# A change to a kernel

A Trainium2 kernel in Tile for eight cores. Each change is traced through the code before it is run; then its result is given, and at the end why.

## The inputs

From the reference program:

~~~python
kernel_name = 'mk_audio_tower_d1_tok_audfeat1024_r4_b118d9'
~~~

The reference program's inputs, by name, type and shape, before any split over the cores:

~~~text
x: bfloat16 [64, 80, 125]
L0_tok_W: bfloat16 [640, 256]
L0_tok_b: bfloat16 [256]
L0_tok_gamma: bfloat16 [256]
L0_tok_beta: bfloat16 [256]
L0_attn_w_q: bfloat16 [256, 256]
L0_attn_w_k: bfloat16 [256, 256]
L0_attn_w_v: bfloat16 [256, 256]
L0_attn_w_o: bfloat16 [256, 256]
L0_ffn_gate_w: bfloat16 [8, 256]
L0_ffn_gate_b: bfloat16 [8]
L0_ffn_w1: bfloat16 [8, 256, 1024]
L0_ffn_b1: bfloat16 [8, 1024]
L0_ffn_w2: bfloat16 [8, 1024, 256]
L0_ffn_b2: bfloat16 [8, 256]
~~~

## The kernel

This version passes the check below. Lines that stand in the diff are not repeated here, as marked.

~~~python
import numpy as np
import concourse.bass as bass
# ... lines 3 to 8 stand in the diff
AX = mybir.AxisListType
ET = mybir.EngineType
P = 128
D = 256
NE = 8
H = 1024
NB = 4
# ... lines 16 to 21 stand in the diff
def _blocks():
    c = np.zeros((P, P), np.float32)
    for p in range(P):
        for q in range(P):
# ... lines 26 to 31 stand in the diff
        self.ops = []
        self.writer = {}
        self.readers = {}
    def add(self, eng, dur, rd, wr, fn, pr):
        i = len(self.ops)
        deps = set()
        for k in rd:
            if k in self.writer:
                deps.add(self.writer[k])
        for k in wr:
            if k in self.writer:
                deps.add(self.writer[k])
            deps |= self.readers.get(k, set())
        for k in rd:
            self.readers.setdefault(k, set()).add(i)
        for k in wr:
            self.writer[k] = i
            self.readers[k] = set()
        deps.discard(i)
        self.ops.append((eng, dur, deps, fn, pr))
    def order(self, slack=150.0):
        n = len(self.ops)
        left = [len(o[2]) for o in self.ops]
        users = [[] for _ in range(n)]
        for i, o in enumerate(self.ops):
            for d in o[2]:
                users[d].append(i)
        ready = [0.0] * n
        free = {}
        cand = {i for i in range(n) if left[i] == 0}
        out = []
        while cand:
            best = None
            for e in {self.ops[i][0] for i in cand}:
                cs = [(max(free.get(e, 0.0), ready[i]), i) for i in cand if self.ops[i][0] == e]
                t0 = min(cs)[0]
                pr, t, i = min((self.ops[i][4], t, i) for t, i in cs if t <= t0 + slack)
                if best is None or t < best[0]:
                    best = (t, i)
            t, i = best
            eng, dur = self.ops[i][0], self.ops[i][1]
            cand.discard(i)
            end = t + dur
            free[eng] = end
            out.append((t, i))
            for u in users[i]:
                ready[u] = max(ready[u], end + self.LAT.get(eng, 130.0))
                left[u] -= 1
                if left[u] == 0:
                    cand.add(u)
        return [i for _, i in sorted(out)]
def kernel(tc, ins, outs):
    nc = tc.nc
    out = outs[0]
# ... lines 86 to 92 stand in the diff
    ):
# ... lines 94 to 107 stand in the diff
        V.memset(epst[:], EPS)
        lqt = sb([P, 1], F32, "lqt")
        V.memset(lqt[:], LQ)
        wt = sb([80, 8, D], BF16, "wt")
# ... lines 112 to 124 stand in the diff
        with tc.manual_schedule(engines={ET.SP, ET.Activation, ET.Pool}):
            for c in range(2):
                SP.dma_start(xs[c][:, 0:NB, 0:125], ins["x"][c * NB:(c + 1) * NB].rearrange("b m t -> m b t"))
            A.dma_start(wt[:], ins["L0_tok_W"].rearrange("(m f) d -> m f d", f=8))
            A.dma_start(brow[:], ins["L0_tok_b"][None, :])
            A.dma_start(hct[:], half[:, :])
            G.dma_start(gam[:], ins["L0_tok_gamma"][None, :].broadcast_to([P, D]))
# ... lines 132 to 138 stand in the diff
            SP.dma_start(blk[:], blkf[:, :])
            SP.dma_start(idf[:], eyef[:, :])
            for e in range(NE):
                SP.dma_start(w1s[e][:], ins["L0_ffn_w1"][e].rearrange("(k p) h -> p k h", p=P))
# ... lines 143 to 148 stand in the diff
        rw = sb([P, 4], F32, "rw")
        qks = sb([P, 1], F32, "qks")
# ... lines 151 to 157 stand in the diff
        tl = {}
        W, C0, C1 = 1, 0, 2
        tags = {}
        def pst(shape, dt, tag, key):
            tl[key] = ps.tile(list(shape), dt, tag=tag, name=key)
# ... lines 163 to 172 stand in the diff
            vm = sb([P, NB, 16, 17], BF16, f"vm{c}")
            G.memset(vm[:].rearrange("p b h d -> p (b h d)"), 0.0)
            for b in range(NB):
                G.memset(vm[32 * b:32 * b + S, b, :, 16:17], 1.0)
            vms.append(vm)
# ... lines 178 to 187 stand in the diff
            plan.add("V", 1, [], ["tok"], lambda: None, W)
            junk = [sb([P, 2, D], BF16, f"junk{i}") for i in range(2)]
            plan.add("V", 5000, [], ["asum1"], lambda: V.tensor_reduce(
                asum[:, 1:2], wall[1][:], AX.XY, ALU.add, apply_absolute_value=True), -1)
            plan.add("A", 4500, [], ["asum0"], lambda: A.activation(
# ... lines 193 to 200 stand in the diff
            plan.add("T", 250, [f"asum{i}" for i in range(4)], ["mm3"], f, -1)
            plan.add("V", 70, ["mm3"], ["wm"], lambda: V.tensor_scalar(
                wm[:], tl["psm"][:], 1.0 / (D * D), 1e-5, ALU.mult, ALU.max), -1)
            plan.add("V", 95, ["wm"], ["rw"], lambda: V.reciprocal(rw[:], wm[:]), -1)
            plan.add("G", 235, ["wm"], ["qks"], lambda: G.tensor_scalar(
                qks[:], wm[:, 0:1], wm[:, 1:2], 0.25, ALU.mult, ALU.mult), W)
            plan.add("G", 230, [], ["idb"], lambda: G.tensor_copy(idb[:], idh), W)
            for n, i in enumerate((1, 0, 2, 3)):
                u = sb([P, 2, D], FP16, f"u{i}")
                ter = sb([P, 2, D], FP16, f"ter{i}")
                if i == 0:
                    plan.add("A", 613, ["rw"], [f"u{i}"], lambda u=u, i=i: A.activation(
                        u[:], wall[i][:], ACT.Copy, bias=RMAGIC, scale=rw[:, i:i + 1]), W)
                else:
                    E, en, du = (V, "V", 263) if i == 1 else (G, "G", 660)
                    plan.add(en, du, ["rw"], [f"u{i}"], lambda u=u, i=i, E=E: E.tensor_scalar(
                        u[:], wall[i][:], rw[:, i:i + 1], RMAGIC, ALU.mult, ALU.add), W)
                plan.add("V", 202, [f"u{i}"], [f"ter{i}"], lambda u=u, ter=ter: V.tensor_scalar(
                    ter[:], u[:], RMAGIC - 1.0, RMAGIC + 1.0, ALU.max, ALU.min), W)
                def f(ter=ter, i=i):
                    pt = pst([P, 2, D], FP16, "mm3", f"pt{i}")
                    for k in range(2):
                        for o in range(2):
                            T.transpose(pt[:, k, o * P:(o + 1) * P], ter[:, o, k * P:(k + 1) * P], idh)
                plan.add("T", 430, [f"ter{i}"], ["mm3"], f, W)
                if i == 1:
                    for y in range(2):
                        plan.add("A", 264, ["mm3"], [f"wk2{y}"], lambda y=y: A.activation(
                            wk2[y][:].rearrange("p k (x y d) -> p y (k x) d", y=2, d=16)[:, y],
                            tl["pt1"][:].rearrange("p k (x y d) -> p y (k x) d", y=2, d=16)[:, y],
                            ACT.Copy, bias=-RMAGIC), W)
                else:
                    plan.add("A", 478, ["mm3"], [f"wT{i}"], lambda i=i: A.activation(
                        wT[i][:], tl[f"pt{i}"][:], ACT.Copy, bias=-RMAGIC), W)
            def f():
                pg = pst([P, 2, NE], BF16, "mm3", "pg")
                for k in range(2):
# ... lines 238 to 248 stand in the diff
            def nm(b):
                return f"{b}_{c}"
            def o(eng, dur, rd, wr, fn):
# ... lines 252 to 258 stand in the diff
            def small(name, n=1, dt=F32):
                return t([P, n], dt, name)
            def stats(src, srck, rdk, nmv, dur=335):
                st, mv = small("st" + nmv, 6), small(nmv, 2)
                o("V", dur, [rdk], ["st" + nmv], lambda: V.bn_stats(st[:], src()))
                o("V", 75, ["st" + nmv], [nmv], lambda: V.bn_aggr(mv[:], st[:]))
                return mv
            def lnv(name, src, rdk, scale=1.0):
                l = small(name)
                o("A", 188, [rdk], [name], lambda: A.activation(l[:], src(), ACT.Ln, bias=epst[:], scale=scale))
                return l
            def expv(name, l, lk, scale, bias=None, biask=None):
                r = small(name)
                o("A", 188 if biask else 94, [lk] + ([biask] if biask else []), [name], lambda: A.activation(
                    r[:], l[:], ACT.Exp, scale=scale, bias=0.0 if bias is None else bias[:]))
                return r
            def quant(sfx, cen, ck, cmk, flk, s1k):
                m, qs, dq = small("m" + sfx), small("qs" + sfx), small("dq" + sfx)
                cm, fl, s1 = tl[nm(cmk)], tl[nm(flk)], tl[nm(s1k)]
                o("V", 130, [cmk, flk], ["m" + sfx], lambda: V.tensor_scalar(
                    m[:], cm[:], 1.0 / 127.0, fl[:], ALU.mult, ALU.max))
                o("V", 75, ["m" + sfx], ["qs" + sfx], lambda: V.reciprocal(qs[:], m[:]))
                o("G", 233, ["m" + sfx, s1k], ["dq" + sfx], lambda: G.tensor_scalar(
                    dq[:], m[:], s1[:], 1.0, ALU.mult, ALU.mult))
                qi, y = t([P, D], FP16, "qi" + sfx), t([P, D], BF16, "y" + sfx)
                o("V", 263, ["qs" + sfx, ck], ["qi" + sfx], lambda: V.tensor_scalar(
                    qi[:], cen[:], qs[:], RMAGIC, ALU.mult, ALU.add))
                o("V", 196, ["qi" + sfx, "dq" + sfx], ["y" + sfx], lambda: V.tensor_scalar(
                    y[:], qi[:], RMAGIC, dq[:], ALU.subtract, ALU.mult))
                return y
            def tpose(y, yk, dst, dk):
                def f():
                    pt = pst([P, 2, P], BF16, mmA, nm("ptp"))
                    for k in range(2):
                        T.transpose(pt[:, k], y[:, k * P:(k + 1) * P], idb[:])
                o("T", 220, [yk, "idb"], [mmA], f)
                o("A", 264, [mmA], [dk], lambda: A.copy(dst, tl[nm("ptp")][:]))
            def f():
                p0 = pst([P, D], F32, mmA, nm("p0"))
                for f_ in range(8):
# ... lines 299 to 305 stand in the diff
                t0[:], tl[nm("p0")][:], mv[:, 0:1], gam[:], ALU.subtract, ALU.mult))
            l0 = lnv("l0", lambda: mv[:, 1:2], "mv0")
            r0 = expv("r0", l0, "l0", -0.5)
            h = t([P, D], F32, "h")
            o("V", 396, ["t0", "r0"], ["h"], lambda: V.scalar_tensor_tensor(
                h[:], t0[:], r0[:], bet[:], ALU.mult, ALU.add))
            mv2 = stats(lambda: h[:], None, "h", "mv2")
            l1 = lnv("l1", lambda: mv2[:, 1:2], "mv2")
            rr = expv("rr", l1, "l1", -1.0)
            cen = t([P, D], F32, "cen")
            o("V", 263, ["h", "mv2"], ["cen"], lambda: V.tensor_scalar(cen[:], h[:], mv2[:, 0:1], None, ALU.subtract))
            cmax = small("cmax")
            rat = small("rat", 1, FP16)
            o("V", 130, ["mv2", "rr"], ["rat"], lambda: V.tensor_scalar(rat[:], mv2[:, 1:2], rr[:], None, ALU.mult))
            o("V", 335, ["cen"], ["cmax"], lambda: V.tensor_reduce(
                cmax[:], cen[:], AX.X, ALU.max, apply_absolute_value=True))
            def f():
                pv = pst([P, 1], F32, mmA, nm("pv"))
                T.matmul(pv[:], blh, rat[:], start=True, stop=True)
            o("T", 60, ["rat"], [mmA], f)
            hb_, hn_ = small("hb"), small("hn")
            o("G", 151, ["l1"], ["hb"], lambda: G.tensor_scalar(hb_[:], l1[:], 0.5, LQ, ALU.mult, ALU.add))
            o("G", 151, ["l1"], ["hn"], lambda: G.tensor_scalar(hn_[:], l1[:], -0.5, 0.0, ALU.mult, ALU.add))
            l2 = lnv("l2", lambda: tl[nm("pv")][:], mmA, 1.0 / S)
            expv("fl", l2, "l2", 0.5, hb_, "hb")
            expv("s1", l2, "l2", -0.5, hn_, "hn")
            y = quant("a", cen, "cen", "cmax", "fl", "s1")
            yT = t([P, 2, P], BF16, "yT")
            tpose(y, "ya", yT[:], "yT")
            kt = [t([P, 2, P], BF16, f"kt{i}") for i in range(2)]
            qt = t([P, 2, P], BF16, "qt")
            def proj(p, w):
# ... lines 338 to 354 stand in the diff
                    T.matmul(pvv[:], yT[:, k], wT[2][:, k], start=(k == 0), stop=(k == 1))
            o("T", 430, ["yT", "wT2"], [mmA], f)
            vm = vms[c]
            def f():
                sc = tl[nm("sc")]
                for i in range(2):
                    for b in range(NB):
                        for j in range(2):
                            for g in range(4):
                                T.matmul(
                                    sc[32 * b:32 * b + 32, g, j * 60 + i * S:j * 60 + i * S + S],
                                    qt[32 * g:32 * g + 32, j, 32 * b:32 * b + 32],
                                    kt[i][32 * g:32 * g + 32, j, 32 * b:32 * b + S],
                                    start=True, stop=True, tile_position=(32 * g, 32 * b),
                                )
            o("T", 600, ["kt0", "kt1", "qt"], ["sc"], f)
            def sv():
                return tl[nm("sc")][:, :, 0:120].rearrange("p g (x k) -> p g x k", k=S)
            mx = t([P, 4, 4], F32, "mx")
# ... lines 374 to 399 stand in the diff
            o("V", 335, [mmB, "ri"], ["o"], lambda: V.tensor_tensor(
                oo[:].rearrange("p (h d) -> p h d", h=16), tl[nm("po")][:, :, 0:16],
                ri[:].unsqueeze(2).broadcast_to([P, 16, 16]), ALU.mult))
            me = stats(lambda: oo[:], None, "o", "me")
            o("V", 190, ["me"], ["me"], lambda: V.tensor_scalar(
                me[:, 1:2], me[:, 0:1], me[:, 0:1], me[:, 1:2], ALU.mult, ALU.add))
            def f():
                pvo = pst([P, 2], F32, mmA, nm("pvo"))
                T.matmul(pvo[:], blk[:], me[:], start=True, stop=True)
            o("T", 120, ["me"], [mmA], f)
            ceno, cmo = t([P, D], F32, "ceno"), small("cmo")
            nm2, vbt = small("nm2"), small("vbt")
            o("V", 126, [mmA], ["nm2"], lambda: V.tensor_scalar(
                nm2[:], tl[nm("pvo")][:, 0:1], tl[nm("pvo")][:, 0:1], None, ALU.mult))
            o("V", 126, [mmA, "nm2"], ["vbt"], lambda: V.tensor_scalar(
                vbt[:], tl[nm("pvo")][:, 1:2], nm2[:], 0.0, ALU.subtract, ALU.max))
            o("V", 263, ["o", mmA], ["ceno"], lambda: V.tensor_scalar(
                ceno[:], oo[:], tl[nm("pvo")][:, 0:1], None, ALU.subtract))
            o("V", 335, ["ceno"], ["cmo"], lambda: V.tensor_reduce(
                cmo[:], ceno[:], AX.X, ALU.max, apply_absolute_value=True))
            l3 = lnv("l3", lambda: vbt[:], "vbt")
            expv("flo", l3, "l3", 0.5, lqt, "lqt")
            expv("s1o", l3, "l3", -0.5)
            yo = quant("o", ceno, "ceno", "cmo", "flo", "s1o")
            yTo = t([P, 2, P], BF16, "yTo")
            tpose(yo, "yo", yTo[:], "yTo")
            def f():
                pw = pst([P, D], F32, mmB, nm("pw"))
                for k in range(2):
                    T.matmul(pw[:], yTo[:, k], wT[3][:, k], start=(k == 0), stop=(k == 1))
            o("T", 430, ["yTo", "wT3"], [mmB], f)
            h2 = t([P, D], F32, "h2")
            o("V", 396, [mmB, "wm", "h"], ["h2"], lambda: V.scalar_tensor_tensor(
                h2[:], tl[nm("pw")][:], wm[:, 3:4], h[:], ALU.mult, ALU.add))
            mv3 = stats(lambda: h2[:], None, "h2", "mv3")
            l4 = lnv("l4", lambda: mv3[:, 1:2], "mv3")
            r3 = expv("r3", l4, "l4", -0.5)
            xn = t([P, D], BF16, "xn")
            o("V", 323, ["h2", "mv3", "r3"], ["xn"], lambda: V.tensor_scalar(
                xn[:], h2[:], mv3[:, 0:1], r3[:], ALU.subtract, ALU.mult))
            tpose(xn, "xn", xnT[:, :, c], "xnT")
            def f():
                pl = pst([P, NE], F32, mmB, nm("pl"))
                T.matmul(pl[:], ones[:], gb[:], start=True, stop=False)
# ... lines 444 to 531 stand in the diff
        with tc.manual_schedule(engines={ET.PE, ET.Activation, ET.DVE, ET.Pool}):
            for i in plan.order():
                plan.ops[i][3]()
        pools["cm"].__exit__(None, None, None)
        every = sb([P, 8, 2 * D], BF16, "every")
        with tc.collective(replica_groups=[list(range(8))], shared_outs=[every[:]], sems=1) as cc:
            (recv,) = cc.sems
            inc = cc.remote_dma_broadcast_einops(every[:], mine[:].rearrange("p c d -> p (c d)"),
                                                 remote_sem=recv, repeat="R p f -> S p R f")
            cc.wait_inc(recv, inc, acquire=[every[:]])
        ov = out.rearrange("(r c b) q d -> b q r c d", r=8, c=2)
        for b in range(NB):
            eng = SP if b % 2 == 0 else A
            eng.dma_start(ov[b], every[32 * b:32 * b + S].rearrange("q r (c d) -> q r c d", c=2))
~~~

## The check

Each version is built for the chip and then run in the instruction-level simulator with its race detector on. The run must end, and the outputs must be finite and agree with the reference within bounds. A version can fail by a data race, a semaphore race, a deadlock, NaN or inf, wrong values, a read of memory that it has not written, or a refusal by the build. The simulator fills memory that was never written with NaN and refuses most reads of bytes that still belong to an earlier tile. Tile gives a tile its slot at its first write; tiles of one tag take their slots in the order in which the code first writes them, while other ready work may be reordered; a deadlock over slots is found when the kernel is built.

## Change 1, to the kernel above

~~~diff
--- before.py
+++ after.py
@@ -3,6 +3,7 @@
 from concourse import mybir
 F32 = mybir.dt.float32
 BF16 = mybir.dt.bfloat16
+I32 = mybir.dt.int32
 FP16 = mybir.dt.float16
 ALU = mybir.AluOpType
 ACT = mybir.ActivationFunctionType
@@ -16,6 +17,7 @@
 S = 30
 EPS = 1e-5
 RMAGIC = 1536.0
+NS = NB * S
 LQ = float(np.log(1e-5 / 127.0))
 def input_shard_spec():
     return {"x": (("core_a", "core_b", "hbm"), None, None)}
@@ -26,6 +28,12 @@
             if p // 32 == q // 32 and p % 32 < S:
                 c[p, q] = 1.0
     return c
+def _half():
+    tri = np.triu(np.ones((P, P)))
+    iota = np.broadcast_to(np.arange(1, NS + 1), (P, NS))
+    valid = (np.arange(P) % 32 < S)[:, None]
+    one = np.ones((P, 1))
+    return np.concatenate([_blocks(), np.eye(P), tri, iota, valid, one], axis=1).astype(np.float16)
 class Plan:
     LAT = {"T": 200}
     def __init__(self):
@@ -86,7 +94,7 @@
     V, A, G, T, SP = nc.vector, nc.scalar, nc.gpsimd, nc.tensor, nc.sync
     blkf = nc.inline_tensor(_blocks() / S, "blkf")
     eyef = nc.inline_tensor(np.eye(P, dtype=np.float32), "eyef")
-    half = nc.inline_tensor(np.concatenate([_blocks(), np.eye(P)], axis=1).astype(np.float16), "half")
+    half = nc.inline_tensor(_half(), "half")
     with (
         tc.sbuf_pool(name="cst", bufs=1) as cst,
         tc.psum_pool(name="ps", bufs=1) as ps,
@@ -94,14 +102,14 @@
         def sb(shape, dt, name):
             return cst.tile(list(shape), dt, name=name)
         A.preload_act_table_set("natural_log_exp_and_others")
+        warm = sb([P, 512], BF16, "warm")
+        V.memset(warm[:], 0.0)
         xs = [sb([80, NB + 1, 128], BF16, f"x{c}") for c in range(2)]
         for c in range(2):
             V.memset(xs[c][:, 0:NB, 125:128], 0.0)
             V.memset(xs[c][:, NB, 0:8], 0.0)
         ones = sb([1, P], BF16, "ones")
         V.memset(ones[:], 1.0)
-        warm = sb([P, 512], BF16, "warm")
-        V.memset(warm[:], 0.0)
         onesf = sb([P, P], F32, "onesf")
         V.memset(onesf[:], 1.0)
         epst = sb([P, 1], F32, "epst")
@@ -112,13 +120,14 @@
         brow = sb([1, D], BF16, "brow")
         blk = sb([P, P], F32, "blk")
         idf = sb([P, P], F32, "idf")
-        hct = sb([P, 2 * P], FP16, "hct")
+        hct = sb([P, 3 * P + NS + 2], FP16, "hct")
         gam = sb([P, D], BF16, "gam")
         bet = sb([P, D], BF16, "bet")
         wall = [sb([P, 2, D], BF16, f"wall{i}") for i in range(4)]
         gw = sb([NE, D], BF16, "gw")
         gb = sb([1, NE], BF16, "gb")
-        b1r = sb([64, P], BF16, "b1r")
+        b1r = sb([P, P], BF16, "b1r")
+        G.memset(b1r[64:P], 0.0)
         b2r = sb([NE, D], BF16, "b2r")
         w1s = [sb([P, 2, H], BF16, f"w1_{e}") for e in range(NE)]
         w2s = [sb([P, 8, D], BF16, f"w2_{e}") for e in range(NE)]
@@ -132,7 +141,7 @@
             G.dma_start(bet[:], ins["L0_tok_beta"][None, :].broadcast_to([P, D]))
             for i, n in ((1, "k"), (0, "q"), (2, "v"), (3, "o")):
                 SP.dma_start(wall[i][:], ins[f"L0_attn_w_{n}"].rearrange("(o p) i -> p o i", p=P))
-            SP.dma_start(b1r[:], ins["L0_ffn_b1"].rearrange("e (m p) -> (e m) p", p=P))
+            SP.dma_start(b1r[0:64], ins["L0_ffn_b1"].rearrange("e (m p) -> (e m) p", p=P))
             SP.dma_start(gw[:], ins["L0_ffn_gate_w"][:, :])
             SP.dma_start(gb[:], ins["L0_ffn_gate_b"][None, :])
             SP.dma_start(b2r[:], ins["L0_ffn_b2"][:, :])
@@ -143,6 +152,11 @@
                 SP.dma_start(w2s[e][:], ins["L0_ffn_w2"][e].rearrange("(m p) o -> p m o", p=P))
         blh = hct[:, 0:P]
         idh = hct[:, P:2 * P]
+        tri = hct[:, 2 * P:3 * P]
+        iota = hct[:, 3 * P:3 * P + NS]
+        valid = hct[:, 3 * P + NS:3 * P + NS + 1]
+        oneh = hct[:, 3 * P + NS + 1:3 * P + NS + 2]
+        vld = sb([P, 1], F32, "vld")
         idb = sb([P, P], BF16, "idb")
         asum = sb([P, 4], F32, "asum")
         wm = sb([P, 4], F32, "wm")
@@ -151,7 +165,6 @@
         wT = [sb([P, 2, D], BF16, f"wT{i}") for i in range(4)]
         wk2 = [sb([P, 2, D], BF16, f"wk2{i}") for i in range(2)]
         gwT = sb([P, 2, NE], BF16, "gwT")
-        b1T = sb([P, 64], F32, "b1T")
         xnT = sb([P, 2, 2, P], BF16, "xnT")
         mine = sb([P, 2, D], BF16, "mine")
         plan = Plan()
@@ -163,10 +176,10 @@
             return tl[key]
         def start():
             pw_ = ps.tile([P, 512], F32, tag="mm3", name="warmps")
-            for _ in range(7):
+            for _ in range(8):
                 T.matmul(pw_[:], warm[:, 0:P], warm[:], start=True, stop=True)
-        plan.add("T", 3000, [], ["mm3"], start, -1)
-        vms, subs, hbufs = [], [], []
+        plan.add("T", 3600, [], ["mm3"], start, -1)
+        vms, subs = [], []
         for i in range(2):
             G.memset(wk2[i][:].rearrange("p a b -> p (a b)"), 0.0)
         for c in range(2):
@@ -178,10 +191,6 @@
             s_ = sb([P, 4, 4, 32], FP16, f"sub{c}")
             G.memset(s_[:, :, :, S:32], 0.0)
             subs.append(s_)
-        for i in range(4):
-            hb = sb([P, 8, 4, 32], BF16, f"hb{i}")
-            G.memset(hb[:].rearrange("p a b c -> p (a b) c")[:, :, S:32], 0.0)
-            hbufs.append(hb)
         def weights():
             def w_(eng, dur, rd, wr, pr=W):
                 return lambda fn: plan.add(eng, dur, rd, wr, fn, pr)
@@ -193,8 +202,8 @@
                 junk[0][:], wall[0][:], ACT.Abs, accum_out=asum[:, 0:1]), -1)
             plan.add("A", 620, [], ["asum2"], lambda: A.activation(
                 junk[1][:], wall[2][:], ACT.Abs, accum_out=asum[:, 2:3]), -1)
-            plan.add("V", 1100, [], ["asum3"], lambda: V.tensor_reduce(
-                asum[:, 3:4], wall[3][:], AX.XY, ALU.add, apply_absolute_value=True), -1)
+            plan.add("A", 620, [], ["asum3"], lambda: A.activation(
+                junk[0][:], wall[3][:], ACT.Abs, accum_out=asum[:, 3:4]), -1)
             def f():
                 p = pst([P, 4], F32, "mm3", "psm")
                 T.matmul(p[:], onesf[:], asum[:], start=True, stop=True)
@@ -238,11 +247,7 @@
                     T.transpose(pg[:, k], gw[:, k * P:(k + 1) * P], idb[:NE, :NE])
             plan.add("T", 150, ["idb"], ["mm3"], f, W)
             plan.add("A", 64, ["mm3"], ["gwT"], lambda: A.copy(gwT[:], tl["pg"][:]), W)
-            def f():
-                pb = pst([P, 64], BF16, "mm3", "pb")
-                T.transpose(pb[:], b1r[:], idb[:64, :64])
-            plan.add("T", 150, ["idb"], ["mm3"], f, W)
-            plan.add("A", 104, ["mm3"], ["b1T"], lambda: A.copy(b1T[:], tl["pb"][:]), W)
+            plan.add("G", 100, [], ["vld"], lambda: G.tensor_copy(vld[:], valid), W)
         def chunk(c):
             mmA, mmB = f"mm{c}", f"mm{c + 2}"
             n_ = [0]
@@ -252,7 +257,7 @@
                 plan.add(eng, dur, [r if r in GL else nm(r) for r in rd], [w if w in GL else nm(w) for w in wr], fn,
                          (0 if c == 0 else 2))
             GL = {"mm0", "mm1", "mm2", "mm3", "sc", "wk20", "wk21", "wT0", "wT2", "wT3", "wm", "qks", "idb", "gwT",
-                  "tok"}
+                  "vld"}
             def t(shape, dt, name):
                 tl[nm(name)] = sb(shape, dt, nm(name))
                 return tl[nm(name)]
@@ -299,7 +304,7 @@
                     lh = xs[c][:].rearrange("m b t -> m (b t)")[:, f_:f_ + 512:4]
                     T.matmul(p0[:], lh, wt[:, f_], start=(f_ == 0), stop=False)
                 T.matmul(p0[:], ones[:], brow[:], start=False, stop=True)
-            o("T", 1950 if c else 2500, [], [mmA], f)
+            o("T", 1100, [], [mmA], f)
             mv = stats(lambda: tl[nm("p0")][:], None, mmA, "mv0")
             t0 = t([P, D], F32, "t0")
             o("V", 396, [mmA, "mv0"], ["t0"], lambda: V.scalar_tensor_tensor(
@@ -338,17 +343,17 @@
                 for j in range(2):
                     for k in range(2):
                         T.matmul(p[:, j], w[:, k, j * P:(j + 1) * P], yT[:, k], start=(k == 0), stop=(k == 1))
-            o("T", 430, ["yT", "wk20"], [mmA], lambda: proj(pst([P, 2, P], F32, mmA, nm("pk0")), wk2[0]))
-            o("T", 430, ["yT", "wk21"], [mmB], lambda: proj(pst([P, 2, P], F32, mmB, nm("pk1")), wk2[1]))
-            o("A", 264, [mmA], ["kt0"], lambda: A.copy(kt[0][:], tl[nm("pk0")][:]))
-            o("V", 331, [mmB], ["kt1"], lambda: V.tensor_copy(kt[1][:], tl[nm("pk1")][:]))
             def f():
                 sc = psc.tile([P, 4, 512], F32, tag="sc", name=nm("sc"))
                 tl[nm("sc")] = sc
                 proj(sc[:, 3, 256:512].rearrange("p (j t) -> p j t", j=2), wT[0])
             o("T", 430, ["yT", "wT0"], ["sc"], f)
+            o("T", 430, ["yT", "wk20"], [mmA], lambda: proj(pst([P, 2, P], F32, mmA, nm("pk0")), wk2[0]))
+            o("T", 430, ["yT", "wk21"], [mmB], lambda: proj(pst([P, 2, P], F32, mmB, nm("pk1")), wk2[1]))
             o("A", 264, ["sc"], ["qt"], lambda: A.copy(
                 qt[:], tl[nm("sc")][:, 3, 256:512].rearrange("p (j t) -> p j t", j=2)))
+            o("V", 331, [mmA], ["kt0"], lambda: V.tensor_copy(kt[0][:], tl[nm("pk0")][:]))
+            o("A", 264, [mmB], ["kt1"], lambda: A.copy(kt[1][:], tl[nm("pk1")][:]))
             def f():
                 pvv = pst([P, D], F32, mmA, nm("pvv"))
                 for k in range(2):
@@ -374,26 +379,34 @@
             sub = subs[c]
             pe = t([P, 16 * 32], BF16, "pe")
             pT = t([P, 16, 32], BF16, "pT")
-            o("V", 565, ["sc"], ["mx"], lambda: V.tensor_reduce(mx[:], sv(), AX.X, ALU.max))
-            o("V", 569, ["sc", "mx"], ["sub"], lambda: V.tensor_tensor(
-                sub[:, :, :, 0:S], sv(), mx[:].unsqueeze(3).broadcast_to([P, 4, 4, S]), ALU.subtract))
-            o("A", 613, ["sub", "qks"], ["pe"], lambda: A.activation(
-                pe[:], sub[:].rearrange("p g x k -> p (g x k)"), ACT.Exp, scale=qks[:]))
+            for g in range(2):
+                gs = slice(2 * g, 2 * g + 2)
+                o("V", 310, ["sc"], [f"mx{g}"], lambda gs=gs: V.tensor_reduce(mx[:, gs], sv()[:, gs], AX.X, ALU.max))
+            for g in range(2):
+                gs = slice(2 * g, 2 * g + 2)
+                o("V", 313, ["sc", f"mx{g}"], [f"sub{g}"], lambda gs=gs: V.tensor_tensor(
+                    sub[:, gs, :, 0:S], sv()[:, gs], mx[:, gs].unsqueeze(3).broadcast_to([P, 2, 4, S]), ALU.subtract))
+                o("A", 350, [f"sub{g}", "qks"], [f"pe{g}"], lambda g=g, gs=gs: A.activation(
+                    pe[:, 256 * g:256 * g + 256], sub[:, gs].rearrange("p g x k -> p (g x k)"), ACT.Exp, scale=qks[:]))
             for b in range(NB):
                 o("A", 358, [mmA, "wm"], [f"vm{b}"], lambda b=b: A.activation(
                     vm[32 * b:32 * b + S, b, :, 0:16],
                     tl[nm("pvv")][32 * b:32 * b + S].rearrange("p (h d) -> p h d", h=16),
                     ACT.Copy, scale=wm[32 * b:32 * b + S, 2:3]))
-            o("V", 602, ["pe"], ["pT"], lambda: V.transpose(pT[:].rearrange("p h k -> p (h k)"), pe[:]))
-            def f():
-                po = pst([P, 16, 17], F32, mmB, nm("po"))
-                for sl in range(16):
-                    g, j, i = sl // 4, (sl // 2) % 2, sl % 2
-                    hh = j * 8 + g * 2 + i
-                    for b in range(NB):
-                        T.matmul(po[32 * b:32 * b + 32, hh], pT[:, sl], vm[:, b, hh],
-                                 start=True, stop=True, tile_position=(0, 32 * b))
-            o("T", 500, ["pT"] + [f"vm{b}" for b in range(NB)], [mmB], f)
+            for g in range(2):
+                o("V", 335, [f"pe{g}"], [f"pT{g}"], lambda g=g: V.transpose(
+                    pT[:, 8 * g:8 * g + 8].rearrange("p h k -> p (h k)"), pe[:, 256 * g:256 * g + 256]))
+                def f(g_=g):
+                    if g_ == 0:
+                        pst([P, 16, 17], F32, mmB, nm("po"))
+                    po = tl[nm("po")]
+                    for sl in range(8 * g_, 8 * g_ + 8):
+                        g, j, i = sl // 4, (sl // 2) % 2, sl % 2
+                        hh = j * 8 + g * 2 + i
+                        for b in range(NB):
+                            T.matmul(po[32 * b:32 * b + 32, hh], pT[:, sl], vm[:, b, hh],
+                                     start=True, stop=True, tile_position=(0, 32 * b))
+                o("T", 260, [f"pT{g}"] + [f"vm{b}" for b in range(NB)], [mmB], f)
             ri = small("ri", 16)
             o("V", 165, [mmB], ["ri"], lambda: V.reciprocal(ri[:], tl[nm("po")][:, :, 16]))
             oo = t([P, D], F32, "o")
@@ -444,88 +457,194 @@
                 for k in range(2):
                     T.matmul(pl[:], xnT[:, k, c], gwT[:, k], start=False, stop=(k == 1))
             o("T", 100, ["xnT", "gwT"], [mmB], f)
-            m8, nm_, ex, es, er, mk = (small("m8", 8), small("nmx"), small("ex", NE), small("es"), small("er"),
-                                       small("mk", NE))
+            m8, nm_, ex, es, er, g1 = (small("m8", 8), small("nmx"), small("ex", NE), small("es"), small("er"),
+                                       small("g1", NE))
+            mk = small("mk", NE, FP16)
             gt = t([P, NE], F32, "gt")
+            gtb = t([P, NE], BF16, "gtb")
             gT = t([NE, P], BF16, "gT")
-            ac = t([P, D], F32, "acc")
+            posm = small("posm", NE)
+            cnt = t([1, NE], I32, "cnt")
+            sel = t([P, NE, NS], BF16, "sel")
+            selT = t([NS, NE, P], BF16, "selT")
+            gsl = t([NS, NE], F32, "gsl")
             o("V", 73, [mmB], ["m8"], lambda: V.max(m8[:], tl[nm("pl")][:]))
+            o("V", 194, [mmB, "m8", "vld"], ["mk"], lambda: V.tensor_scalar(
+                mk[:], tl[nm("pl")][:], m8[:, 1:2], vld[:], ALU.is_ge, ALU.mult))
             o("G", 151, ["m8"], ["nmx"], lambda: G.tensor_scalar(nm_[:], m8[:, 0:1], -1.0, 0.0, ALU.mult, ALU.add))
             o("A", 245, [mmB, "nmx"], ["ex"], lambda: A.activation(
                 ex[:], tl[nm("pl")][:], ACT.Exp, bias=nm_[:], accum_out=es[:]))
+            def f():
+                pc = pst([1, NE], F32, mmA, nm("pc"))
+                T.matmul(pc[:], oneh, mk[:], start=True, stop=True)
+            o("T", 60, ["mk"], [mmA], f)
+            def f():
+                pp = pst([P, NE], F32, mmB, nm("pp"))
+                T.matmul(pp[:], tri, mk[:], start=True, stop=True)
+            o("T", 60, ["mk"], [mmB], f)
+            o("V", 70, [mmA], ["cnt"], lambda: V.tensor_scalar(cnt[:], tl[nm("pc")][:], 1.0, None, ALU.max))
+            o("V", 77, [mmB, "mk"], ["posm"], lambda: V.tensor_tensor(posm[:], tl[nm("pp")][:], mk[:], ALU.mult))
+            for e in range(NE):
+                o("V", 110, ["posm"], [f"sel{e}"], lambda e=e: V.tensor_scalar(
+                    sel[:, e], iota, posm[:, e:e + 1], None, ALU.is_equal))
             o("V", 75, ["ex"], ["er"], lambda: V.reciprocal(er[:], es[:]))
-            o("V", 194, [mmB, "m8", "er"], ["mk"], lambda: V.tensor_scalar(
-                mk[:], tl[nm("pl")][:], m8[:, 1:2], er[:], ALU.is_ge, ALU.mult))
-            o("V", 77, ["mk", "ex"], ["gt"], lambda: V.tensor_tensor(gt[:], mk[:], ex[:], ALU.mult))
-            def f():
-                pgt = pst([NE, P], F32, mmB, nm("pgt"))
-                T.transpose(pgt[:], gt[:], idf[:])
-            o("T", 250, ["gt"], [mmB], f)
-            o("A", 158, [mmB], ["gT"], lambda: A.copy(gT[:], tl[nm("pgt")][:]))
-            def f():
-                pb2 = pst([P, D], F32, mmA, nm("pb2"))
-                T.matmul(pb2[:], gT[:], b2r[:], start=True, stop=True)
-            o("T", 213, ["gT"], [mmA], f)
-            o("V", 335, [mmA, "h2"], ["acc"], lambda: V.tensor_tensor(ac[:], tl[nm("pb2")][:], h2[:], ALU.add))
-        pools = {}
+            o("V", 77, ["mk", "ex"], ["g1"], lambda: V.tensor_tensor(g1[:], mk[:], ex[:], ALU.mult))
+            o("V", 130, ["g1", "er"], ["gt"], lambda: V.tensor_scalar(gt[:], g1[:], er[:], None, ALU.mult))
+            o("G", 100, ["gt"], ["gtb"], lambda: G.tensor_copy(gtb[:], gt[:]))
+        def regs(c):
+            cnt = tl[f"cnt_{c}"]
+            for E, en in ((T, "T"), (A, "A"), (V, "V")):
+                def f(E=E, en=en):
+                    if en not in rg:
+                        rg[en] = [E.alloc_register(f"n{en}{i}") for i in range(NE)]
+                        ks = {k: E.alloc_register(f"k{en}{k}") for k in (1, 2, 4, NS)}
+                        for k, r in ks.items():
+                            E.reg_mov(r, k)
+                        rg[en + "k"] = ks
+                    E.load(rg[en], cnt[0:1, 0:NE])
+                plan.add(en, 700, [f"cnt_{c}"], [f"rg{en}"], f, (1 if c == 0 else 3))
+        def shapes(E, en, e):
+            n, k = rg[en][e], rg[en + "k"]
+            one = (k[1], k[1])
+            if en == "T":
+                s_ = [E.shape_register(3 * e + i) for i in range(3)]
+                E.move_shape(s_, [[(k[1], n), one, one, one], [(0, n), (k[1], k[4]), one, one],
+                                  [(k[1], n), (k[NS], k[4]), one, one]])
+            else:
+                s_ = [E.shape_register(2 * e + i) for i in range(2)]
+                E.move_shape(s_, [[(k[1], n), (k[NS], k[2]), one, one], [(k[1], n), (k[NS], k[4]), one, one]])
+            return s_
+        pools, rg = {}, {}
+        sh = {}
+        def bank(tag, shape, dt, key):
+            if "psh" not in pools:
+                psc_cm.__exit__(None, None, None)
+                pools["cm"] = tc.psum_pool(name="psh", bufs=1, reuse_waits="tile")
+                pools["psh"] = pools["cm"].__enter__()
+            tl[key] = pools["psh"].tile(list(shape), dt, tag=tag, name=key)
+            return tl[key]
+        xg = [sb([P, 2, NS], BF16, f"xg{i}") for i in range(2)]
+        hs = [sb([P, 2, 4, NS], BF16, f"hs{i}") for i in range(2)]
+        yts = [sb([P, 2, NS], BF16, f"yts{i}") for i in range(2)]
+        ysb = [sb([NS, D], BF16, f"ys{i}") for i in range(2)]
+        for i in range(2):
+            G.memset(yts[i][:].rearrange("p a b -> p (a b)"), 0.0)
         def ffn(c):
             pr = 3 + c
-            mmA = f"mm{c}"
+            mmA, mmB = f"mm{c}", f"mm{c + 2}"
+            L = lambda k: tl[f"{k}_{c}"]
+            seq = ["sc"] if c == 0 else []
+            def o(eng, dur, rd, wr, fn):
+                plan.add(eng, dur, rd, wr, fn, pr)
+            def sr(en, e):
+                return sh[(en, c, e)]
+            def ld(en, e):
+                def f():
+                    sh[(en, c, e)] = shapes({"T": T, "A": A, "V": V}[en], en, e)
+                o(en, 60 if en != "T" else 20, [f"rg{en}"], [f"sh{en}{e}"], f)
+            def dyn(ap, r):
+                return ap.shape_from_register(r)
+            def gather(e):
+                ld("T", e)
+                def f():
+                    px = bank("x", [P, 2, NS], F32, f"px{c}")
+                    r = sr("T", e)[0]
+                    for k in range(2):
+                        T.matmul(dyn(px[:, k], r), L("xn")[:, k * P:(k + 1) * P], dyn(L("sel")[:, e], r),
+                                 start=True, stop=True)
+                o("T", 60, [f"xn_{c}", f"sel{e}_{c}", f"shT{e}"], ["x"] + (seq if e == 0 else []), f)
+                ld("A", e)
+                o("A", 230, ["x", f"shA{e}"], [f"xg{e % 2}"], lambda: A.activation(
+                    dyn(xg[e % 2][:], sr("A", e)[0]), dyn(tl[f"px{c}"][:], sr("A", e)[0]), ACT.Copy))
             def f1(e):
-                hb = hbufs[2 * c + e % 2]
+                ld("V", e)
                 for i in range(2):
-                    bk = f"ph{e % 2}{i}"
                     def f(i=i):
-                        if "psh" not in pools:
-                            psc_cm.__exit__(None, None, None)
-                            pools["cm"] = tc.psum_pool(name="psh", bufs=1, reuse_waits="tile")
-                            pools["psh"] = pools["cm"].__enter__()
-                        ph = pools["psh"].tile([P, 4, 120], F32, tag=f"ph{e % 2}{i}", name=f"ph{i}")
-                        tl[f"ph{c}{e}{i}"] = ph
+                        ph = bank(f"h{i}", [P, 4, NS], F32, f"ph{c}{i}")
+                        r, rb, ro = sr("T", e)
+                        T.matmul(dyn(ph[:], ro), b1r[:],
+                                 dyn(idb[:, 8 * e + 4 * i:8 * e + 4 * i + 4].unsqueeze(2).broadcast_to([P, 4, NS]), rb),
+                                 start=True, stop=False)
                         for m in range(4):
                             for k in range(2):
-                                T.matmul(ph[:, m].rearrange("p (b t) -> p b t", t=S),
-                                         w1s[e][:, k, (4 * i + m) * P:(4 * i + m + 1) * P],
-                                         xnT[:, k, c].rearrange("p (b t) -> p b t", t=32)[:, :, 0:S],
-                                         start=(k == 0), stop=(k == 1))
-                    plan.add("T", 500, [f"xnT_{c}", f"w{e}"], [bk] + (["sc"] if c == 0 and e == 0 and i == 0 else []),
-                             f, pr)
-                    for m in range(4):
-                        def f(m=m, i=i):
-                            ph = tl[f"ph{c}{e}{i}"][:, m].rearrange("p (b t) -> p b t", t=S)
-                            mm = 4 * i + m
-                            dst = hb[:, mm, :, 0:S]
-                            bia = b1T[:, e * 8 + mm:e * 8 + mm + 1]
-                            if i == 0:
-                                A.activation(dst, ph, ACT.Relu, bias=bia)
-                            else:
-                                V.tensor_scalar(dst, ph, bia, 0.0, ALU.add, ALU.max)
-                        plan.add("AV"[i], 250, [bk, "b1T"], [f"hb{c}{e % 2}{i}{m}"], f, pr)
+                                T.matmul(dyn(ph[:, m], r), w1s[e][:, k, (4 * i + m) * P:(4 * i + m + 1) * P],
+                                         dyn(xg[e % 2][:, k], r), start=False, stop=(m == 3 and k == 1))
+                    o("T", 290, [f"xg{e % 2}", f"w{e}", "idb"], [f"h{i}"], f)
+                    def f(i=i):
+                        src, dst = tl[f"ph{c}{i}"][:], hs[e % 2][:, i]
+                        if i == 0:
+                            A.activation(dyn(dst, sr("A", e)[1]), dyn(src, sr("A", e)[1]), ACT.Relu)
+                        else:
+                            V.tensor_scalar(dyn(dst, sr("V", e)[1]), dyn(src, sr("V", e)[1]), 0.0, None, ALU.max)
+                    o("AV"[i], 290, [f"h{i}", f"sh{'AV'[i]}{e}"], [f"hs{e % 2}{i}"], f)
             def f2(e):
-                hb = hbufs[2 * c + e % 2]
-                def f():
-                    py = pst([P, D], F32, mmA, f"py{c}")
-                    for m in range(8):
-                        T.matmul(py[:], hb[:, m].rearrange("p b t -> p (b t)"),
-                                 w2s[e][:, m], start=(m == 0), stop=(m == 7))
-                plan.add("T", 1050, [f"hb{c}{e % 2}{i}{m}" for i in range(2) for m in range(4)] + [f"w{e}"], [mmA], f,
-                         pr)
-                def f():
-                    ac = tl[f"acc_{c}"]
-                    dst = ac[:] if e < NE - 1 else mine[:, c]
-                    V.scalar_tensor_tensor(dst, tl[f"py{c}"][:], tl[f"gt_{c}"][:, e:e + 1], ac[:], ALU.mult, ALU.add)
-                plan.add("V", 396, [mmA, f"gt_{c}"], [f"acc_{c}"], f, pr)
+                def f():
+                    py = bank("yt", [P, 2, NS], F32, f"pyt{c}")
+                    r = sr("T", e)[0]
+                    for oh in range(2):
+                        for m in range(8):
+                            T.matmul(dyn(py[:, oh], r), w2s[e][:, m, oh * P:(oh + 1) * P],
+                                     dyn(hs[e % 2][:, m // 4, m % 4], r), start=(m == 0), stop=(m == 7))
+                o("T", 450, [f"hs{e % 2}0", f"hs{e % 2}1", f"w{e}"], ["yt"], f)
+                o("V", 230, ["yt"], [f"yts{e % 2}"], lambda: V.tensor_copy(
+                    dyn(yts[e % 2][:], sr("V", e)[0]), dyn(tl[f"pyt{c}"][:], sr("V", e)[0])))
+                def f():
+                    pt = pst([NS, 2, P], BF16, mmB, f"py{c}")
+                    for oh in range(2):
+                        T.transpose(pt[:, oh], yts[e % 2][:, oh], idb[:])
+                o("T", 150, [f"yts{e % 2}"], [mmB], f)
+                src = lambda: tl[f"py{c}"][:].rearrange("s a b -> s (a b)")
+                if e % 2 == 0:
+                    o("V", 330, [mmB, f"gsl_{c}"], [f"ys{e % 2}"], lambda: V.tensor_scalar(
+                        ysb[e % 2][:], src(), L("gsl")[:, e:e + 1], None, ALU.mult))
+                else:
+                    o("A", 357, [mmB, f"gsl_{c}"], [f"ys{e % 2}"], lambda: A.activation(
+                        ysb[e % 2][:], src(), ACT.Copy, scale=L("gsl")[:, e:e + 1]))
+                def f():
+                    T.matmul(tl[f"pacc{c}"][:], L("selT")[:, e], ysb[e % 2][:], start=False, stop=(e == NE - 1))
+                o("T", 140, [f"ys{e % 2}", f"selT_{c}"], [mmA], f)
+            def tail_route():
+                def f():
+                    p = pst([NS, NE, P], BF16, mmB, f"pselT{c}")
+                    for e in range(NE):
+                        T.transpose(p[:, e], L("sel")[:, e], idb[:])
+                o("T", 550, [f"sel{e}_{c}" for e in range(NE)], [mmB], f)
+                o("A", 980, [mmB], [f"selT_{c}"], lambda: A.copy(L("selT")[:], tl[f"pselT{c}"][:]))
+                def f():
+                    p = pst([NS, NE], F32, mmB, f"pgsl{c}")
+                    for e in range(NE):
+                        T.matmul(p[:, e:e + 1], L("sel")[:, e], L("gtb")[:, e:e + 1], start=True, stop=True)
+                o("T", 250, [f"gtb_{c}"], [mmB], f)
+                o("V", 80, [mmB], [f"gsl_{c}"], lambda: V.tensor_copy(L("gsl")[:], tl[f"pgsl{c}"][:]))
+                def f():
+                    p = pst([NE, P], F32, mmB, f"pgt{c}")
+                    T.transpose(p[:], L("gt")[:], idf[:])
+                o("T", 250, [f"gt_{c}"], [mmB], f)
+                o("A", 158, [mmB], [f"gT_{c}"], lambda: A.copy(L("gT")[:], tl[f"pgt{c}"][:]))
+                def f():
+                    p = pst([P, D], F32, mmA, f"pacc{c}")
+                    T.matmul(p[:], L("gT")[:], b2r[:], start=True, stop=False)
+                o("T", 140, [f"gT_{c}"], [mmA], f)
+            gather(0)
             f1(0)
+            gather(1)
+            tail_route()
             for e in range(NE):
                 if e < NE - 1:
                     f1(e + 1)
                 f2(e)
+                if e < NE - 2:
+                    gather(e + 2)
+            o("V", 335, [mmA, f"h2_{c}"], ["mine"], lambda: V.tensor_tensor(
+                mine[:, c], tl[f"pacc{c}"][:], L("h2")[:], ALU.add))
         for e in range(NE):
             plan.add("D", 9000 if e == 0 else 3180, [], [f"w{e}"], lambda: None, 0)
         weights()
         chunk(0)
         chunk(1)
+        regs(0)
         ffn(0)
+        regs(1)
         ffn(1)
         psc_cm = tc.psum_pool(name="psc", bufs=1)
         psc = psc_cm.__enter__()
~~~

### Trace

1. The diff, hunk by hunk.
 - `I32`, `NS = 120`, `_half()`: the table widens to 3·128+120+2 = 506 fp16 columns (blocks, eye, tri, iota, valid, one).
 - `warm` moves up; `hct` widens; `b1r` becomes [128,128], with rows 64:128 zeroed on Pool; `vld` is new.
 - `b1T`, `pb` and `hbufs` are removed; `asum3` moves to ScalarE and reuses `junk[0]`.
 - q projection moves ahead of k; the kt0/kt1 evacuations swap engines; softmax, transpose and `po` split into two halves.
 - Routing gains `mk`, `cnt` (int32), `posm`, `sel`, `selT`, `gsl`, `gtb`.
 - `regs` loads counts into registers; `shapes` writes shape registers 3e..3e+2 on T and 2e, 2e+1 on A and V.
 - `ffn` becomes gather, f1, f2 and a scatter into `pacc`; psh tags are x, h0, h1, yt.

2. Constants. The slices of `hct` are 0:128, 128:256, 256:384, 384:504, 504:505 and 505:506, which match the concatenation order. `_half` uses `NS`, defined above it. `vld` copies `valid` on Pool, SBUF to SBUF, before `mk` reads it through key "vld". Closed.

3. `b1r` bias. `b1r` rows 8e+m hold the biases, and the rhs is `idb[:, 8e+4i : 8e+4i+4]` broadcast over slots. The product is b1r[8e+4i+m, p]. For e=7, i=1 the columns are 60..63, inside the 64 loaded rows; the zeroed rows contribute 0, not NaN. `start=True` covers all four m blocks, and later matmuls add with `start=False`, with the same n. Closed as long as n is one value throughout.

4. Attention halves. `mx[:, gs]` is [P,2,4]; `pe` halves are 256 columns, as are `pT` halves (8·32). The first `po` function creates the tile and the second takes `tl[nm("po")]`. Both write mmB in key order, with no other mmB operation added between them. `ri` reads mmB after the second. The q projection writes `sc` bank 3, columns 256:512, and scores occupy at most 120 columns per bank. Score matmuls wait on `qt`. Closed.

5. PSUM sizes. `pselT` is 8·128·2 = 2048 bytes, exactly a bank. `ph` is 4·120·4 = 1920; `px` and `pyt` are 960. Four psh tags take the four banks freed from `psc`. Could psh open while chunk 1 still uses `sc`? `gather(0)` of c=0 writes "sc" through `seq`, so it depends on every sc reader of both chunks. Closed.

6. Accumulation in shared banks. `pgsl` columns each start and finish one matmul, so clearing earlier bits loses nothing. `pyt` finishes oh=0 before starting oh=1. `pacc` holds mmA open, and after tail_route only the scatter matmuls write mmA. By the Trainium skill's PSUM page, a start clears bits of its whole bank on the quadrants it writes, not data; here no second start meets an open group. Closed.

7. Slots beyond n. `yts` is zeroed, then V writes n columns and the transpose reads all 120. Leftovers are finite while every written value is finite. `gsl` is 0 for slots beyond the count, because `sel` is 0 there. A count of zero becomes 1 through `ALU.max`, and its `sel` column is zero. Closed while T, A and V agree on n.

8. Do the engines agree on n? Shape registers depend on e only: `E.shape_register(3 * e + i)`. `sh[(en, c, e)]` is distinct per chunk, but c=0 and c=1 receive handles to the same register numbers. Chunk 1's `ld("T", e)` therefore overwrites what chunk 0 uses. The Plan must order it after every chunk 0 use on T.

9. The keys. `ld` declares `[f"rg{en}"], [f"sh{en}{e}"]`. The gather matmul lists `f"shT{e}"`. The f1 matmul lists `[f"xg{e % 2}", f"w{e}", "idb"]`, although its body does `r, rb, ro = sr("T", e)`. The f2 matmul lists hs keys and w, although its body uses `sr("T", e)[0]`. Neither reads shT. The V copy of `pyt` lists only `["yt"]` and uses `sr("V", e)[0]`. The A and V relu operations do list their sh keys.
 So chunk 1's `ld("T", e)` waits for regs(1) on T and for chunk 0's gather(e), not for chunk 0's f1(e) or f2(e).

10. Does regs(1) hold it back? It writes rgT after all readers of rgT, which are chunk 0's eight `ld("T")`. Those read only rgT, so all eight can issue right after regs(0). Then regs(1) needs only `cnt_1`. It carries priority 3, like ffn(0).

11. Does the ordering reach that window? `order` takes the best priority among operations startable within 150 of the earliest. Chunk 1's ld has priority 4, so it goes in when T has no priority-3 operation within 150.
 The expert matmuls of ffn(0) begin only after chunk 1's `sub` operations (step 5). Chunk 1 then has softmax, output projection, norms and routing left, several microseconds. ffn(0) costs T about 60+2·290+450+150+140, near 1400 per expert, over 11000 for eight. Weights w7 arrive at 9000+7·3180 = 31260. `cnt_1` is thus expected inside ffn(0).

12. Last trip, e=7. Gather(7) can be done well ahead of f1(7), because it does not read w7. After f1(7), f2(7) waits for V's relu: 200 latency, 290 work, 130 latency. Little chunk 0 T work remains beyond f2(6)'s own waits, so T has gaps above 150. Chunk 1's `ld("T", 7)` is ready and 20 long, so it fits ahead of f2(7), or already ahead of f1(7) while w7 is awaited. The same can hold for any e whose f1(e) or f2(e) is still to issue when regs(1) and gather(e) are done. PE is under `manual_schedule`, so this traced order is the program order.

13. Effect. Chunk 0's matmul then runs with chunk 1's count n1, while A or V evacuates with n0. Top-2 of 8 over 120 tokens gives counts averaging 30, different per chunk. If n1 < n0, columns n1..n0 of the new `ph` or `pyt` tile are not written, and A or V reads bytes of the bank's previous tile. If n1 > n0, T reads `xg` or `hs` columns past what was filled, possibly never written. Neither tile is cleared: only `yts` gets a memset.

14. Could a Tile semaphore mend this? Semaphores order memory; the value in a register follows T's own program order, which has the overwrite first. No printed line re-loads chunk 0's shape. The suspicion stands.

15. Other places. `cnt` is int32 SBUF written by V from PSUM; `regs` waits on its key. `junk[0]` is written twice by A and never read. `mk` uses two fp32 pointer scalars, the same dtype as the VectorE page requires. GpSimd operands (`gtb`, `vld`) are SBUF. Whether 24 shape registers exist, the Trainium skill does not say. No further fault found.

16. Weighing. The one fault is the missing shT (and shV) reads in f1 and f2, letting chunk 1's shape load overtake chunk 0's use. It depends on modelled timing, but the window spans several experts. Mismatched counts should first show as an evacuation reading PSUM columns of an earlier tile, or a matmul reading unwritten slots; wrong finite values or NaN are the alternatives if those reads are tolerated. Forecast: failure by such a read.

Verdict before the run: it reads memory that it has not written, or goes out of bounds (chance of passing: 27 in 100).

### Result

The version read memory that it had not written, or went out of bounds.

~~~text
concourse.bass_interp.WorkerFailure: Worker process crashed during simulation: 1 (exit code 1), 5 (exit code 1), 7 (exit code 1), 8 (exit code 1)
Worker 1 raised RuntimeError: Attempt to read data for psum tensor pyt0_1427 (id: 81) accessed memory that's potentially conflicting with
- pyt0_1383 (line 524, id: 78)
(The other workers' errors are in this exception's `raised`, and on stderr.)
~~~

## Trying a fix

Steps 9 to 13 found this fault: the V copy's read of `pyt0_1427` (id 81) overlaps bytes still held by `pyt0_1383` (id 78), both chunk 0 tiles. The f1 and f2 matmuls need `shT`, and that copy needs `shV`, among their reads.

~~~diff
--- before.py
+++ after.py
@@ -570,5 +570,5 @@
                                 T.matmul(dyn(ph[:, m], r), w1s[e][:, k, (4 * i + m) * P:(4 * i + m + 1) * P],
                                          dyn(xg[e % 2][:, k], r), start=False, stop=(m == 3 and k == 1))
-                    o("T", 290, [f"xg{e % 2}", f"w{e}", "idb"], [f"h{i}"], f)
+                    o("T", 290, [f"xg{e % 2}", f"w{e}", "idb", f"shT{e}"], [f"h{i}"], f)
                     def f(i=i):
                         src, dst = tl[f"ph{c}{i}"][:], hs[e % 2][:, i]
@@ -586,6 +586,6 @@
                             T.matmul(dyn(py[:, oh], r), w2s[e][:, m, oh * P:(oh + 1) * P],
                                      dyn(hs[e % 2][:, m // 4, m % 4], r), start=(m == 0), stop=(m == 7))
-                o("T", 450, [f"hs{e % 2}0", f"hs{e % 2}1", f"w{e}"], ["yt"], f)
-                o("V", 230, ["yt"], [f"yts{e % 2}"], lambda: V.tensor_copy(
+                o("T", 450, [f"hs{e % 2}0", f"hs{e % 2}1", f"w{e}", f"shT{e}"], ["yt"], f)
+                o("V", 230, ["yt", f"shV{e}"], [f"yts{e % 2}"], lambda: V.tensor_copy(
                     dyn(yts[e % 2][:], sr("V", e)[0]), dyn(tl[f"pyt{c}"][:], sr("V", e)[0])))
                 def f():
~~~

Every use of a shape register now reads its key, so chunk 1's `ld` for an expert follows all chunk 0 uses on that engine, and both sides of each tile take one count. The edges only point backward in the plan, so no cycle arises and no space is added. What remains is a fault the crash hid, such as bf16 gate rounding or a race in routing; that risk is moderate. Chance of passing: 75 in 100.

The patched version passed the check.

The run confirms that the added keys remove the stale read and expose no second fault. It does not show which of the three reads was needed, nor which engine slipped, and the patched version was not run on a chip. The patch cures the fault. Of the change it gives up only chunk 1's early `ld` for an expert on T and V. The operations on A already declared `shA`, so no further place needs mending.

## Why change 1 failed

In the Plan, the only order that an operation can rely on comes from the keys that it declares; the rest follows modelled times and priorities. That rule is the code's own: `add` builds its dependencies from `rd` and `wr` and never looks into a body. Before the change these lines used fixed slices and no shape registers, so there was no such state to order.

A chip running this order would lose or replace rows of chunk 0 on any core where chunk 1's count is the smaller for an expert whose load has slipped in; a larger count reaches only slots whose `gsl` is 0, which is harmless while the values there are finite (not run).

The trace in hindsight. The forecast was right. Step 9 decided it, and steps 10 to 12 show how chunk 1's load can slip in. Step 13 predicted the stale PSUM read.

Recounted: 60+580+450+150+140 = 1380, eight experts 11040, and 9000+7·3180 = 31260. One detail is wrong: step 1 lists `mk` as gained, though the old routing already had it and the change turns it into an fp16 mask with `vld` in place of the gate factor. No later step rests on that.

Step 11's arrival of `cnt_1` inside ffn(0) is an estimate; the result fits it but prints no timing. Step 13 spells out only T being overtaken, though step 9 lists the V copy as well. Step 15 closes `cnt` on its Plan key, and the patched version passes with that load on V unchanged. It also passes with count registers shared by both chunks, so reloading them was no fault in the check.

To carry over. When a kernel orders its operations by declared keys and adds registers that are reused across chunks, check that every operation whose body uses a register also declares that register's key, on each engine.
